# A change to a kernel

A Trainium2 kernel in raw Bass. Each change is traced through the code before it is run; then its result is given, and at the end why.

## The inputs

The reference program's inputs, by name, type and shape:

~~~text
x: float32 [8, 128, 128]
ctx_1024: float32 [8, 77, 128]
mask_1x1xSxS2_bk1: bool [1, 1, 128, 77]
L0_attn_ln_gamma: float32 [128]
L0_attn_ln_beta: float32 [128]
L0_attn_w_qkv: float32 [128, 384]
L0_attn_b_qkv: float32 [384]
L0_attn_w_out: float32 [128, 128]
L0_attn_b_out: float32 [128]
L0_xattn_Wq: float32 [128, 128]
L0_xattn_Wkv: float32 [128, 256]
L0_xattn_Wp: float32 [128, 128]
L0_xattn_bp: float32 [128]
L0_xattn_ln_g: float32 [8]
L0_xattn_ln_b: float32 [8]
L0_ffn_gate_w: float32 [8, 128]
L0_ffn_down_w: float32 [8, 64, 128]
L0_ffn_down_b: float32 [8, 64]
L0_ffn_up_w: float32 [8, 128, 64]
L0_ffn_up_b: float32 [8, 128]
L1_attn_ln_w: float32 [128]
L1_attn_ln_b: float32 [128]
L1_attn_r_w1: float32 [128, 64]
L1_attn_r_b1: float32 [64]
L1_attn_r_w2: float32 [64, 1]
L1_attn_r_b2: float32 [1]
L1_attn_Wq: float32 [128, 128]
L1_attn_bq: float32 [128]
L1_attn_Wk: float32 [128, 128]
L1_attn_bk: float32 [128]
L1_attn_Wv: float32 [128, 128]
L1_attn_bv: float32 [128]
L1_attn_Wo: float32 [128, 128]
L1_attn_bo: float32 [128]
L1_attn_in_w: float32 [128, 512]
L1_attn_conv_w: float32 [256, 4]
L1_attn_conv_b: float32 [256]
L1_attn_xproj_w: float32 [256, 40]
L1_attn_dt_w: float32 [8, 256]
L1_attn_dt_b: float32 [256]
L1_attn_A_log: float32 [256, 16]
L1_attn_Dp: float32 [256]
L1_attn_out_w: float32 [256, 128]
L1_xattn_W_q: float32 [128, 128]
L1_xattn_W_k: float32 [128, 128]
L1_xattn_W_v: float32 [128, 128]
L1_xattn_W_o: float32 [128, 128]
L1_ffn_gate_w: float32 [128, 8]
L1_ffn_Wg: float32 [8, 128, 256]
L1_ffn_Wu: float32 [8, 128, 256]
L1_ffn_Wd: float32 [8, 256, 128]
~~~

## The kernel

This version passes the check below. Parts that the changes do not touch are left out, as marked.

~~~python
from contextlib import ExitStack
import math
import numpy as np
import concourse.bass as bass
from concourse import mybir
F32 = mybir.dt.float32
BF16 = mybir.dt.bfloat16
U8 = mybir.dt.uint8
ALU = mybir.AluOpType
ACT = mybir.ActivationFunctionType
AX = mybir.AxisListType
B, T, D = 8, 128, 128
H, HD = 16, 8
G = 4
J = H // G
NU = B * G
NC = 77
VW = 32
HB = B // 2
E0, BN = 8, 64
KSEL = T // 4
TS = T - KSEL
DC, DS, DTR = 4, 16, 8
DIN = 2 * D
NH = DIN // 128
E1, IW = 8, 256
NI = IW // 128
EPS = 1e-5
MASKED = -1e30
K_PARTS = [(0, 32), (32, 64), (64, 96)] + [(n, n + 8) for n in range(96, B * H, 8)]
class Ring:
    def __init__(self, banks, full, copied, jobs):
        self.banks, self.full, self.copied, self.jobs = banks, full, copied, jobs
        self.index = {name: n for n, name in enumerate(jobs)}
        self.filled = self.emptied = 0
    def fill(self, pe, name):
        n, size = self.filled, len(self.banks)
        assert self.jobs[n] == name, (self.jobs[n], name)
        if n >= size:
            pe.wait_ge(self.copied, n - size + 1)
        self.filled += 1
        return self.banks[n % size]
    def take(self, reader, name):
        n = self.emptied
        assert self.jobs[n] == name, (self.jobs[n], name)
        reader.wait_ge(self.full, n + 1)
        self.emptied += 1
        return self.banks[n % len(self.banks)]
    def wait_copied(self, eng, *names):
        eng.wait_ge(self.copied, max(self.index[n] for n in names) + 1)
    def drain(self, pe):
        if self.filled:
            pe.wait_ge(self.copied, self.filled)
class Count:
    def __init__(self, sem):
        self.sem, self.n = sem, 0
    def then(self, ins):
        ins.then_inc(self.sem, 1)
        self.n += 1
        return self.n
# ... lines 61 to 85 left out
        self.xb_ready = sem(f"{name}_xb_ready")
ACT_JOBS = (["ctxT.0", "ctxT.1", "x0T.0", "x0T.1", "q1.0", "k1.0", "q1.1", "k1.1"]
            + ["x1T.0", "down3T", "up3T", "gate3T", "x1T.1", "k2.0", "k2.1", "q2T.0", "q2T.1"]
            + ["x2T.0"] + [f"hid.{t}.{c}" for c in range(2) for t in range(4)]
            + ["xnT.0", "xnT.1", "router.0", "router.1", "srow.0", "srow.1", "W5T", "xprojT", "Wdt.0", "Wdt.1", "k5.0", "k5.1", "v5.0", "v5.1", "xpT.0", "xpT.1"]
            + ["qa", "ka", "permT.0", "permT.1"] + [f"conv.{h}.{c}" for h in range(2) for c in range(2)]
            + [f"z.{h}.{c}" for h in range(2) for c in range(2)] + [f"delta.{h}.{c}" for h in range(2) for c in range(2)]
            + ["x4T.0", "x4T.1", "q5.0", "q5.1", "x5T.0"])
DVE_JOBS = (["v1.0", "v1.1", "kv.0", "kv.1", "kv.2", "kv.3", "q2.0", "q2.1"]
            + ["x2T.1", "logits8", "cT", "cexp", "up.0", "up.1", "scol"]
            + ["cumU", "va", "BC.0", "BC.1", "oaT", "dposA.0", "dposA.1", "dposS.0", "dposS.1", "dl.0", "dl.1", "x5T.1", "logits6"])
def build(nc, a, out):
    ctx = ExitStack()
    with ctx:
        _build(nc, ctx, a, out)
def _build(nc, ctx, a, out):
    def sb(name, shape, dt=F32):
        return ctx.enter_context(nc.sbuf_tensor(name, shape, dt))
    def sem(name):
        return ctx.enter_context(nc.semaphore(name))
    PS = ctx.enter_context(nc.psum_tensor("PS", [128, 8, 512], F32))
    ident = sb("ident", [128, 128])
    identb = sb("identb", [128, 128], BF16)
    before = sb("before", [128, 128])
    after = sb("after", [128, 128])
# ... lines 111 to 113 left out
    headmask = sb("headmask", [128, J])
# ... lines 115 to 117 left out
    earlier = sb("earlier", [8, 8, 8])
# ... lines 119 to 144 left out
    inw4 = sb("inw4", [128, 2 * DIN]); convw = sb("convw", [128, DIN, DC]); convb = sb("convb", [128, NH])
# ... lines 146 to 152 left out
    X = [sb(f"X{i}", [128, B, D]) for i in range(2)]
    XH = sb("XH", [128, B, D])
    XB = sb("XB", [128, B, D])
# ... lines 156 to 171 left out
    R = sb("R", [128, B, D]); st = sb("st", [128, B, 6]); mv = sb("mv", [128, B, 2]); ve = sb("ve", [128, B]); rstd = sb("rstd", [128, B])
# ... lines 173 to 177 left out
    aring = Ring([0, 1, 2, 3], sem("act_bank_full"), sem("act_bank_copied"), ACT_JOBS)
    dring = Ring([4, 5, 6, 7], sem("dve_bank_full"), sem("dve_bank_copied"), DVE_JOBS)
# ... lines 180 to 182 left out
    def event(name):
        if name not in ev:
            ev[name] = sem(name)
        return ev[name]
# ... lines 187 to 189 left out
    def bank4(i, p=128):
        return PS[0:p, i, :].rearrange("p (b t) -> p b t", b=4)
    x_src = a["x"].rearrange("b t d -> t b d")
    def col(ap):
        return ap.rearrange("(p o) -> p o", o=1)
    def row(ap, p=128):
        return ap.rearrange("(o n) -> o n", o=1).to_broadcast([p, ap.shape[0]])
# ... lines 197 to 233 left out
    def loaded(eng, *keys):
        for k in keys:
            eng.wait_ge(ld[k], need[k])
    def load(eng, *keys):
        for k in keys:
            for dst, src in loads[k]:
                eng.dma_start(dst, src, allow_slow_non_contiguous=True).then_inc(ld[k], 16)
    W768 = B * TS
    du = untransposed[:].rearrange("p (h n) -> p h n", h=NH)
    xc = V2full[:, 0:NH * W768].rearrange("p (h n) -> p h n", h=NH)
    zs = V2full[:, NH * W768:2 * NH * W768].rearrange("p (h n) -> p h n", h=NH)
    delta = big[:, 0:2 * W768].rearrange("p (h n) -> p h n", h=NH)
    def spare(t):
        return t[:].rearrange("p b d -> p (b d)")[:, 0:W768]
# ... lines 248 to 251 left out
    NDA, NDB, NHS, NHC = len(dA), len(dBu), len(hst), len(hC)
    kM2flat = kM2[:].rearrange("p j b n -> p (j b n)")
    Bsb = [kM2flat[:, i * W768:(i + 1) * W768] for i in range(2)]
    Csb = [kM2flat[:, 2 * W768:3 * W768], spare(XH)]
# ... lines 256 to 259 left out
    PADT = DC - 1 + T
    xpT = sb("xpT", [128, B, PADT])
# ... lines 262 to 265 left out
    pos = sb("pos", [128, B]); posa = sb("posa", [128, B])
    Perm = gt; PermT = eq
    qTa = ctxT[:].rearrange("p b t -> p (b t)")[:, 0:B * KSEL].rearrange("p (b k) -> p b k", b=B); kMa = PT[:].rearrange("p a j t -> p (a j t)")[:, 0:J * B * KSEL].rearrange("p (j b k) -> p j b k", j=J, b=B); va = R[:, 0:2, :]
    Pa = convw[:].rearrange("p n c -> p (n c)").rearrange("p (n k) -> p n k", k=KSEL)
    PaT = XB[:].rearrange("p b d -> p (b d)").rearrange("p (n k) -> p n k", k=KSEL)
    mxa = sb("mxa", [128, 2 * H]); sma = sb("sma", [128, 2 * H])
    oa, oaT = R[:, 2:4, :], R[:, 4:6, :]
    qGa = qG[:].rearrange("p i g t -> p (i g t)").rearrange("p (g b k) -> p g b k", g=G, b=B)
    Ebflat = Eb[0:96].rearrange("p a j t -> p (a j t)")
    sqb = sq[0:96].rearrange("p b d -> p (b d)").bitcast(BF16)
    BC, BC3 = Ebflat[:, 0:W768], Ebflat[:, W768:].bitcast(BF16)[:, 0:W768]
    BCh, BCm = sqb[:, 0:W768], sqb[:, W768:2 * W768]
    dpos = qc
# ... lines 279 to 290 left out
    def _(sp):
        load(sp, "x0", "a1")
        sp.wait_ge(event("upb_zero"), 1)
        load(sp, "l2", "l3", "l4", "l5", "ssm", "bc4", "g6")
        sp.wait_ge(dring.full, dring.index["dl.1"] + 1)
        sp.dma_start(Wg6, a["L1_ffn_Wg"].rearrange("e d n -> d e n")).then_inc(experts_loaded, 16)
        sp.dma_start(Wu6, a["L1_ffn_Wu"].rearrange("e d n -> d e n")).then_inc(experts_loaded, 16)
# ... lines 298 to 304 left out
    def _(pool):
        P_ = nc.gpsimd
        def step(ins):
            pool.wait_ge(pool_step.sem, pool_step.then(ins))
        def affine(t, op, pattern, multiplier=1):
            return P_.affine_select(out=t, in_=t, compare_op=op, fill=1.0, base=0, pattern=pattern,
                                    channel_multiplier=multiplier)
# ... lines 312 to 315 left out
        step(P_.memset(eps_col[:], EPS))
        affine(ident[:], ALU.not_equal, [[-1, 128]]).then_inc(const_ready, 1)
        pool.wait_ge(const_ready, 1)
        P_.memset(identb[:], 0.0)
# ... lines 320 to 336 left out
        def value_ones(*values):
            for v in values:
                ins = P_.memset(v[:, :, :, HD:VW], 0.0)
            step(ins)
            for v in values:
                ins = P_.memset(v[:, :, :, HD:HD + 1], 1.0)
            ins.then_inc(event("v_ones"), 1)
        powers = Count(ln_rstd)
        def rstds():
            for c in range(2):
                pool.wait_ge(ln_var, powers.n + 1)
                h = slice(c * HB, (c + 1) * HB)
                powers.then(P_.tensor_tensor(out=rstd[:, h], in0=ve[:, h], in1=neg_half[:], op=ALU.pow))
        def attention_pool(at, query_jobs, meanwhile={}, later=None):
            def queries(b):
                aring.wait_copied(pool, query_jobs[b // HB])
                if b >= 2:
                    pool.wait_ge(at.scores_ready, G * (b - 1))
                P_.tensor_tensor(out=qG[:, b % 2], in0=qT[:, b, :].rearrange("p (o t) -> p o t", o=1).to_broadcast([128, G, T]),
                                 in1=groupmask[:].rearrange("p (g o) -> p g o", o=1).to_broadcast([128, G, T]), op=ALU.mult)\
                    .then_inc(at.queries_ready, 1)
# ... lines 358 to 370 left out
        def wide(bias):
            return bias[:].rearrange("p (o n) -> p o n", o=1).to_broadcast([128, B, D])
# ... lines 373 to 375 left out
        def key_squares():
            dring.wait_copied(pool, "kv.3")
            P_.tensor_tensor(out=sq[0:NC], in0=qc[0:NC], in1=qc[0:NC], op=ALU.mult).then_inc(event("k_sq"), 1)
        k_parts = iter(K_PARTS)
        def key_rstds():
            if (part := next(k_parts, None)) is None:
                return
            n = slice(*part)
            pool.wait_ge(event("k_ss"), 2)
            P_.tensor_tensor(out=hr1[0:NC, n], in0=hvar[0:NC, n], in1=half_bh[0:NC, 0:n.stop - n.start], op=ALU.pow)\
                .then_inc(event("k_rstd"), 1)
        def residual1():
            loaded(pool, "x0", "x1", "a1")
            step(P_.tensor_tensor(out=XB[:], in0=X[0][:], in1=X[0][:], op=ALU.add))
            P_.tensor_tensor(out=XB[:], in0=XB[:], in1=wide(bo1), op=ALU.add).then_inc(at1.xb_ready, 1)
        def residual2():
            loaded(pool, "l2")
            P_.tensor_tensor(out=XB[:], in0=X[1][:], in1=wide(bp2), op=ALU.add).then_inc(at2.xb_ready, 1)
# ... lines 394 to 437 left out
    def _(act):
        A_ = nc.scalar.activation
        def step(ins):
            act.wait_ge(act_step.sem, act_step.then(ins))
        def copy_out(name, dst, view, func=ACT.Identity, **kw):
            A_(dst, view(aring.take(act, name)), func, **kw).then_inc(aring.copied, 1)
        def masked(name, dst, view, scale, shift):
            i = aring.take(act, name)
            for j in range(J):
                ins = A_(dst(j), view(i), ACT.Identity, scale=scale[:, j:j + 1],
                         **({"bias": shift[:, j:j + 1]} if shift is not None else {}))
            ins.then_inc(aring.copied, 1)
        def bank_full(i):
            return PS[:, i, :]
        def bank_ctx(i):
            return PS[:, i, 0:HB * NC].rearrange("p (b n) -> p b n", b=HB)
        def half(t, c):
            return t[:, c * HB:(c + 1) * HB, :]
        def attention_scalar(at, between):
            nk = at.nk
            for s in range(-1, NU + 16):
# ... lines 459 to 468 left out
                if s >= 6 and (s - 6) % G == 0 and (s - 6) // G < B:
                    b = (s - 6) // G
                    act.wait_ge(at.pv_done, G * b + G)
                    if b:
                        act.wait_ge(at.out_ready, b)
                    A_(outT[:], bank4(5 + b % 2), ACT.Copy).then_inc(at.outT_copied, 1)
                if s >= 12 and (s - 12) % G == 0 and (s - 12) // G < B:
                    b = (s - 12) // G
                    act.wait_ge(at.normedT_ready, b + 1)
                    if b >= 2:
                        act.wait_ge(at.proj_ready, b - 1)
                    A_(oNT[:, b % 2, :], PS[:, 7, 0:128], ACT.Copy).then_inc(at.normedT_copied, 1)
                if s in between:
                    between[s]()
        tables = iter(range(8))
        def table(func):
            k = next(tables)
            A_(table_out[:, k:k + 1], eps_col[:], func)
# ... lines 487 to 497 left out
        def x1_half():
            copy_out("x1T.0", half(xT, 0), bank4)
            copy_out("down3T", down3T[:], bank_full)
        def mixture_weights():
            copy_out("up3T", up3T[:], bank4)
            copy_out("gate3T", gate3T[:], lambda i: PS[:, i, 0:E0])
# ... lines 504 to 506 left out
        def key2_copies(c):
            masked(f"k2.{c}", lambda j: kM2[:, j, c * HB:(c + 1) * HB, :], bank_ctx, sc2, sh2)
        key2_copies(0)
        table(ACT.Sqrt)
        act.wait_ge(event("q_ss"), 1)
        A_(hr0[:], hss[:], ACT.Sqrt, scale=1.0 / HD, bias=eps_col[:]).then_inc(event("q_std"), 1)
        table(ACT.Exp)
        key2_copies(1)
# ... lines 515 to 517 left out
        dring.wait_copied(act, "logits8")
        A_(g8[:], g8[:], ACT.Exp).then_inc(event("gate3_exp"), 1)
        for c in range(2):
            for t in range(4):
# ... lines 522 to 540 left out
        act.wait_ge(event("small4"), 1)
        masked("ka", lambda j: kMa[:, j, :, :], lambda i: PS[:, i, 0:B * KSEL].rearrange("p (b k) -> p b k", b=B),
               headmask, mb4)
        for c in range(2):
            copy_out(f"permT.{c}", half(PermT, c), bank4)
        W384 = HB * TS
        def silu(name, dst, h, c):
            kw = {"bias": convb[:, h:h + 1]} if name == "conv" else {}
            copy_out(f"{name}.{h}.{c}", dst[:, h, c * W384:(c + 1) * W384], lambda i: PS[:, i, 0:W384], ACT.Silu, **kw)
        silu("conv", xc, 0, 0)
        act.wait_ge(event("pa_shifted"), 1)
        A_(Pa, Pa, ACT.Exp, scale=1 / math.sqrt(HD)).then_inc(event("pa_exp"), 1)
        loaded(act, "ssm")
        A_(Aneg[:], Alog[:], ACT.Exp).then_inc(event("a_exp"), 1)
        silu("conv", xc, 0, 1)
        for c in range(2):
            silu("conv", xc, 1, c)
        for h in range(NH):
            for c in range(2):
                silu("z", zs, h, c)
        for h in range(NH):
            for c in range(2):
                i = aring.take(act, f"delta.{h}.{c}")
                w = slice(c * W384, (c + 1) * W384)
                A_(sp_abs[:, h, w], PS[:, i, 0:W384], ACT.Abs, bias=dtb[:, h:h + 1])
                A_(sp_relu[:, h, w], PS[:, i, 0:W384], ACT.Relu, bias=dtb[:, h:h + 1]).then_inc(aring.copied, 1)
            act.wait_ge(aring.copied, aring.emptied)
            A_(sp_exp[:, h, :], sp_abs[:, h, :], ACT.Exp, scale=-1.0).then_inc(event("sp_exp"), 1)
        for h in range(NH):
            act.wait_ge(event("sp_exp"), h + 1)
            A_(sp_log[:, h, :], sp_exp[:, h, :], ACT.Ln, bias=1.0).then_inc(event("sp_log"), 1)
        def decay(n):
            s, h = n // NH, n % NH
            if n < NH:
                act.wait_ge(event("delta_ready"), n + 1)
            if n >= NDA:
                act.wait_ge(event("h_ready"), n - NDA + 1)
            A_(dA[n % NDA].rearrange("p (b t) -> p b t", b=B)[:, :, 1:TS],
               delta[:, h, :].rearrange("p (b t) -> p b t", b=B)[:, :, 1:TS],
               ACT.Exp, scale=Aneg[:, h, s:s + 1]).then_inc(event("dA_ready"), 1)
        for h in range(NH):
            decay(h)
        for s in range(DS):
            act.wait_ge(event("bc_ready"), s + 1)
            if s >= 2:
                act.wait_ge(event("dBu_ready"), NH * (s - 1))
            A_(Bsb[s % 2].rearrange("p (c n) -> p c n", c=2), PS[:, 4:6, 0:W384], ACT.Copy)\
                .then_inc(event("b_copied"), 1)
            if s >= 2:
                act.wait_ge(event("hC_ready"), NH * (s - 1))
            A_(Csb[s % 2].rearrange("p (c n) -> p c n", c=2), PS[:, 6:8, 0:W384], ACT.Copy)\
                .then_inc(event("c_copied"), 1)
            if s:
                for h in range(NH):
                    decay(NH * s + h)
        for c in range(2):
            copy_out(f"x4T.{c}", half(xT, c), bank4)
        for c in range(2):
            copy_out(f"q5.{c}", half(qT, c), bank4)
        attention_scalar(at5, {NU + 5: lambda: copy_out("x5T.0", half(xT, 0), bank4)})
        for k in range(E1 * NI * 2):
            if k == NI * 2:
                dring.wait_copied(act, "logits6")
                A_(aff[:], aff[:], ACT.Exp).then_inc(event("aff_exp"), 1)
            act.wait_ge(event("gate_ready"), k + 1)
            if k >= 4:
                act.wait_ge(event("hidden_ready"), k - 3)
            A_(silu6[k % 4], PS[:, k % 2, :], ACT.Silu).then_inc(event("silu_ready"), 1)
    @block.vector
    def _(dve):
        V_ = nc.vector
        def step(ins):
            dve.wait_ge(dve_step.sem, dve_step.then(ins))
        def take(name):
            return dring.take(dve, name)
        def bank_full(i, p=128, n=512):
            return PS[0:p, i, 0:n]
        def half(t, c):
            return t[:, c * HB:(c + 1) * HB, :]
        var_sent = Count(ln_var)
        def norm_stats(src, c):
            for b in range(c * HB, (c + 1) * HB):
                ins = V_.bn_stats(st[:, b, :], src[:, b, :])
            step(ins)
            for b in range(c * HB, (c + 1) * HB):
                ins = V_.bn_aggr(mv[:, b, :], st[:, b, :])
            step(ins)
            var_sent.then(V_.tensor_scalar(ve[:, c * HB:(c + 1) * HB], mv[:, c * HB:(c + 1) * HB, 1], EPS, None, ALU.add))
        def norm_apply(src, dst, done, c):
            norm_apply.taken += 1
            dve.wait_ge(ln_rstd, norm_apply.taken)
            for b in range(c * HB, (c + 1) * HB):
                ins = V_.tensor_scalar(dst[:, b, :], src[:, b, :], mv[:, b, 0:1], rstd[:, b:b + 1],
                                       ALU.subtract, ALU.mult)
            ins.then_inc(event(done), 1)
        norm_apply.taken = 0
        def centre(W, k):
            w = W.rearrange("p (h d) -> p h d", h=H)
            step(V_.tensor_reduce(wmean[:, k, :], w, axis=AX.X, op=ALU.add))
            step(V_.tensor_scalar(wmean[:, k, :], wmean[:, k, :], 1.0 / HD, None, ALU.mult))
            return V_.tensor_tensor(w, w, wmean[:, k, :].rearrange("p (h o) -> p h o", o=1).to_broadcast([128, H, HD]),
                                    ALU.subtract)
        def head_sums(rows, squares, sums):
            dve.wait_ge(event(squares), 1)
            V_.tensor_reduce(hss[0:rows], sq[0:rows].rearrange("p b (h d) -> p (b h) d", d=HD), axis=AX.X,
                             op=ALU.add).then_inc(event(sums), 1)
            dve.wait_ge(event(sums), 1)
            V_.tensor_scalar(hvar[0:rows], hss[0:rows], 1.0 / HD, EPS, ALU.mult, ALU.add).then_inc(event(sums), 1)
            dve.wait_ge(event(sums), 2)
        def head_scale(rows, rstds, done):
            V_.tensor_tensor(sq[0:rows].rearrange("p b (h d) -> p (b h) d", d=HD),
                             qc[0:rows].rearrange("p b (h d) -> p (b h) d", d=HD),
                             rstds[0:rows].rearrange("p (n o) -> p n o", o=1).to_broadcast([rows, B * H, HD]),
                             ALU.mult).then_inc(event(done), 1)
        def attention_vector(at, between):
            nk = at.nk
            def scores(u):
                return PS[:, u % 3, 0:J * nk].rearrange("p (j k) -> p j k", j=J)
            for s in range(-1, NU + 21):
                if s + 1 < NU:
                    u = s + 1
                    dve.wait_ge(at.scores_ready, u + 1)
                    if u >= 3:
                        dve.wait_ge(at.shifted, u - 2)
                    V_.tensor_reduce(mx[:, u % 3, :], scores(u), axis=AX.X, op=ALU.max).then_inc(at.max_ready, 1)
                def row_of(lag):
                    b = (s - lag) // G
                    return b if s >= lag and (s - lag) % G == 0 and b < B else None
# ... lines 669 to 715 left out
        def wide(v, shape):
            return v.rearrange("p (b o) -> p b o", o=1).to_broadcast(shape)
# ... lines 718 to 740 left out
        def weights2():
            loaded(dve, "l2")
            centre(Wq2[:], 1).then_inc(event("w2_centred"), 1)
            step(V_.tensor_reduce(dmask[:], ident[:].rearrange("p (h d) -> p d h", d=HD), axis=AX.X, op=ALU.add))
            step(V_.tensor_tensor(gbpick[:], gbrow2[:], dmask[:].rearrange("p (o d) -> p o d", o=1).to_broadcast([128, 2, HD]),
                                  ALU.mult))
            step(V_.tensor_reduce(gb2[:], gbpick[:], axis=AX.X, op=ALU.add))
            V_.tensor_scalar(sc2[:], headmask[:], gb2[:, 0:1], None, ALU.mult)
            V_.tensor_scalar(sh2[:], headmask[:], gb2[:, 1:2], None, ALU.mult).then_inc(event("small2"), 1)
        def weights5():
            loaded(dve, "l5")
            V_.tensor_scalar(maskneg[:], mask8[:], MASKED, None, ALU.mult)
            step(V_.tensor_reduce(nmasked[:], mask8[:], axis=AX.X, op=ALU.add))
            step(V_.tensor_scalar(anykey[:], nmasked[:], float(NC), None, ALU.is_lt))
        def key_variances():
            head_sums(NC, "k_sq", "k_ss")
# ... lines 757 to 811 left out
        for c in range(2):
            h = slice(c * HB, (c + 1) * HB)
            V_.tensor_tensor(half(R, c), half(X[0], c), bank4(take(f"up.{c}")), ALU.add).then_inc(dring.copied, 1)
            dve.wait_ge(dring.copied, dring.emptied)
            for b in range(c * HB, (c + 1) * HB):
# ... lines 817 to 832 left out
        aring.wait_copied(dve, "srow.1")
        V_.tensor_copy(scol[:], PS[:, take("scol"), 0:B]).then_inc(dring.copied, 1)
        dve.wait_ge(dring.copied, dring.emptied)
        V_.tensor_tensor(eq, Srow, wide(scol[:], [128, B, T]), ALU.is_equal).then_inc(event("equal_scores"), 1)
# ... lines 837 to 840 left out
        step(V_.tensor_tensor(rank[:], rank[:], ties[:], ALU.add))
        V_.tensor_scalar(unsel[:], rank[:], float(KSEL), None, ALU.is_ge).then_inc(event("unsel"), 1)
        V_.tensor_scalar(sel[:], rank[:], float(KSEL), None, ALU.is_lt)
        i = take("cumU")
# ... lines 845 to 851 left out
        loaded(dve, "l4", "ssm")
        V_.tensor_scalar(mb4[:], headmask[:], bqk4[:, 1:2], None, ALU.mult).then_inc(event("small4"), 1)
        V_.tensor_tensor(va, PS[:, take("va"), 0:256].rearrange("p (b n) -> p b n", b=2),
                         bv4[:].rearrange("p (o n) -> p o n", o=1).to_broadcast([128, 2, D]), ALU.add)\
# ... lines 856 to 866 left out
        step(V_.tensor_tensor(Pa, Pa, wide(sma[:], [128, 2 * H, KSEL]), ALU.mult))
        V_.transpose(PaT.rearrange("p n k -> p (n k)"), Pa.rearrange("p n k -> p (n k)")).then_inc(event("paT"), 1)
        W384 = HB * TS
        for c in range(2):
            V_.tensor_copy(BC[:, c * W384:(c + 1) * W384], PS[0:96, take(f"BC.{c}"), 0:W384]).then_inc(dring.copied, 1)
        dve.wait_ge(dring.copied, dring.emptied)
        step(V_.tensor_copy(BCh, BC))
# ... lines 874 to 876 left out
        V_.tensor_copy(BC3[32:64], BCm[32:64])
        V_.tensor_tensor(BC3[64:96], BC[64:96], BCm[64:96], ALU.subtract).then_inc(event("bc_parts"), 1)
        dve.wait_ge(event("a_exp"), 1)
        V_.tensor_scalar(Aneg[:], Aneg[:], -1.0, None, ALU.mult)
        for h in range(NH):
            dve.wait_ge(event("sp_exp"), h + 1)
            step(V_.tensor_scalar(sp_abs[:, h, :], sp_exp[:, h, :], 1.0, -1.0, ALU.add, ALU.add))
            step(V_.tensor_tensor(sp_abs[:, h, :], sp_exp[:, h, :], sp_abs[:, h, :], ALU.subtract))
            step(V_.tensor_tensor(sp_relu[:, h, :], sp_abs[:, h, :], sp_relu[:, h, :], ALU.add))
        for i in range(NDA):
            V_.memset(dA[i].rearrange("p (b t) -> p b t", b=B)[:, :, 0:1], 0.0)
        for h in range(NH):
            dve.wait_ge(event("sp_log"), h + 1)
            V_.tensor_tensor(delta[:, h, :], sp_log[:, h, :], sp_relu[:, h, :], ALU.add).then_inc(event("delta_ready"), 1)
        for h in range(NH):
            dve.wait_ge(event("delta_ready"), h + 1)
            V_.tensor_tensor(du[:, h, :], delta[:, h, :], xc[:, h, :], ALU.mult).then_inc(event("du_ready"), 1)
        dve.wait_ge(event("oa_ready"), 1)
        for c in range(4):
            ins = V_.tensor_copy(oa[32 * c:32 * c + 32, :, :],
                                 PS[32 * c:32 * c + 32, 4 + c, 0:256].rearrange("p (b n) -> p b n", b=2))
        ins.then_inc(event("oa_copied"), 1)
        def scan(m):
            dve.wait_ge(event("dBu_ready"), m + 1)
            dve.wait_ge(event("dA_ready"), m + 1)
            if m >= NHS:
                dve.wait_ge(event("hC_ready"), m - NHS + 1)
            V_.tensor_tensor_scan(hst[m % NHS], dA[m % NDA], dBu[m % NDB], 0.0, ALU.mult, ALU.add)\
                .then_inc(event("h_ready"), 1)
        for n in range(NH * DS):
            s, h = n // NH, n % NH
            dve.wait_ge(event("b_copied"), s + 1)
            if n < NH:
                dve.wait_ge(event("du_ready"), n + 1)
            if n >= NDB:
                dve.wait_ge(event("h_ready"), n - NDB + 1)
            V_.tensor_tensor(dBu[n % NDB], du[:, h, :], Bsb[s % 2], ALU.mult).then_inc(event("dBu_ready"), 1)
            if n >= 1:
                scan(n - 1)
        scan(NH * DS - 1)
        n = NH * DS - 1
        dve.wait_ge(event("c_copied"), DS)
        dve.wait_ge(event("h_ready"), n + 1)
        dve.wait_ge(event("hC_used"), n - NHC + 1)
        V_.tensor_tensor(hC[n % NHC], hst[n % NHS], Csb[(DS - 1) % 2], ALU.mult).then_inc(event("last_hC_ready"), 1)
        V_.tensor_copy(oaT, PS[:, take("oaT"), 0:256].rearrange("p (b t) -> p b t", b=2)).then_inc(dring.copied, 1)
        for h in range(NH):
            dve.wait_ge(event("hC_used"), NH * (DS - 1) + h + 1)
            V_.tensor_tensor(xc[:, h, :].rearrange("p (c n) -> p c n", c=2), PS[:, 2 * h:2 * h + 2, 0:W384],
                             zs[:, h, :].rearrange("p (c n) -> p c n", c=2), ALU.mult).then_inc(event("y_gated"), 1)
        loaded(dve, "bc4")
        for c in range(2):
# ... lines 929 to 932 left out
        for c in range(2):
            V_.tensor_copy(dpos[0:TS, c * HB:(c + 1) * HB, :],
                           PS[0:TS, take(f"dposS.{c}"), :].rearrange("p (b n) -> p b n", b=HB)).then_inc(dring.copied, 1)
        for c in range(2):
            i = take(f"dl.{c}")
# ... lines 938 to 943 left out
        attention_vector(at5, {})
        V_.tensor_copy(half(xT, 1), bank4(take("x5T.1"))).then_inc(dring.copied, 1)
        dve.wait_ge(at5.x_ready, B)
        for e in range(E1 + 1):
# ... lines 948 to 984 left out
    def _(pe):
        M_ = nc.tensor.matmul
        def fill(ring, name):
            return ring.fill(pe, name)
        def half(t, c):
            return t[:, c * HB:(c + 1) * HB, :]
        def flat(ap):
            return ap.rearrange("p b t -> p (b t)")
        def transposes(name, srcs, rows, cols, ring=aring):
            i = fill(ring, name)
            for k, src in enumerate(srcs):
                ins = nc.tensor.transpose(PS[0:cols, i, k * rows:(k + 1) * rows], src, ident[0:rows, 0:rows])
            ins.then_inc(ring.full, 1)
        def product(ring, name, lhsT, rhs, rows=128, cols=512):
            i = fill(ring, name)
            M_(PS[0:rows, i, 0:cols], lhsT, rhs, start=True, stop=True).then_inc(ring.full, 1)
        def row_products(ring, name, lhsTs, rhs, rows=128, width=D):
            i = fill(ring, name)
            for k, lhsT in enumerate(lhsTs):
                ins = M_(PS[0:rows, i, k * width:(k + 1) * width], lhsT, rhs, start=True, stop=True)
            ins.then_inc(ring.full, 1)
        def transposed_half(stage, c, X_, ready, per_half, ring=aring):
            pe.wait_ge(ready, per_half * (c + 1))
            transposes(f"{stage}.{c}", [X_[:, b, :] for b in range(c * HB, (c + 1) * HB)], 128, 128, ring)
        def x_transposed(stage, X_, ready, per_half):
            for c in range(2):
                transposed_half(stage, c, X_, ready, per_half)
# ... lines 1012 to 1029 left out
                def row_of(lag):
                    b = (s - lag) // G
                    return b if s >= lag and (s - lag) % G == 0 and b < B else None
# ... lines 1033 to 1085 left out
        def x1_half():
            transposed_half("x1T", 0, X[1], at1.x_ready, HB)
            loaded(pe, "l3")
            transposes("down3T", [down3[:, k, :] for k in range(4)], 128, 128)
        def mixture_weights():
            transposes("up3T", [up3[:, 2 * k:2 * k + 2, :].rearrange("p e c -> p (e c)") for k in range(4)], 128, 128)
            transposes("gate3T", [gate3[:]], E0, 128)
# ... lines 1093 to 1105 left out
        def hidden(c, ts):
            if c:
                dring.wait_copied(pe, "x2T.1")
            else:
                aring.wait_copied(pe, "x2T.0")
            for t in ts:
                product(aring, f"hid.{t}.{c}", down3T[:, t * 128:(t + 1) * 128], half(xT, c))
# ... lines 1113 to 1127 left out
        for c in range(2):
            pe.wait_ge(event("hid_scaled"), 4 * (c + 1))
            i = fill(dring, f"up.{c}")
            for b4 in range(HB):
# ... lines 1132 to 1135 left out
                ins = M_(dst, cT[:, b:b + 1].to_broadcast([128, 128]), upb3[:], start=False, stop=True)
            ins.then_inc(dring.full, 1)
        loaded(pe, "l4")
        x_transposed("xnT", XH, event("xh4"), 1)
# ... lines 1140 to 1147 left out
        for b in range(B):
            ins = nc.tensor.transpose(PS[:, i, b:b + 1], Srow[0:1, b, :], ident[0:1, 0:1])
        ins.then_inc(dring.full, 1)
        loaded(pe, "l5")
        transposes("W5T", [W5[:, k, :] for k in range(4)], 128, 128)
        loaded(pe, "ssm")
        i = fill(aring, "xprojT")
        for h in range(NH):
            ins = nc.tensor.transpose(PS[0:DTR, i, h * 128:(h + 1) * 128], xproj[:, h, 0:DTR], ident[:])
        ins.then_inc(aring.full, 1)
        aring.wait_copied(pe, "xprojT")
        for h in range(NH):
# ... lines 1160 to 1168 left out
        for c in range(2):
            i = fill(aring, f"xpT.{c}")
            for b4 in range(HB):
                ins = M_(PS[:, i, b4 * T:(b4 + 1) * T], XH[:, c * HB + b4, :], Perm[:, c * HB + b4, :], start=True, stop=True)
            ins.then_inc(aring.full, 1)
        loaded(pe, "ssm")
        pe.wait_ge(event("ssm_weights"), 1)
        aring.wait_copied(pe, "xpT.1")
        W384 = HB * TS
        chosen = xpT[:, :, DC - 1 + TS:]
# ... lines 1179 to 1181 left out
        for b in range(B):
            n, c = b // 4, b % 4
            ins = M_(PS[32 * c:32 * c + 32, i, n * D:(n + 1) * D], chosen[:, b, :], Wqkvo4[:, 2, :], start=True, stop=True)
        ins.then_inc(dring.full, 1)
        for c in range(2):
            transposes(f"permT.{c}", [Perm[:, b, :] for b in range(c * HB, (c + 1) * HB)], 128, 128)
        def conv(h, c):
            i = fill(aring, f"conv.{h}.{c}")
            for j in range(DC):
                ins = M_(PS[:, i, 0:W384], convin[:, j, 128 * h:128 * h + 128],
                         xpT[:, c * HB:(c + 1) * HB, j:j + TS], start=(j == 0), stop=(j == DC - 1))
            ins.then_inc(aring.full, 1)
        conv(0, 0)
        dring.drain(pe)
# ... lines 1196 to 1200 left out
                ins = M_(PS[32 * c:32 * c + 32, 4 + g, n * 128:(n + 1) * 128].rearrange("p (j k) -> p j k", j=J),
                         qGa[:, g, b, :], kMa[:, :, b, :], start=True, stop=True)
        ins.then_inc(event("sa_ready"), 1)
        conv(0, 1)
        for c in range(2):
            conv(1, c)
        for h in range(NH):
            for c in range(2):
                product(aring, f"z.{h}.{c}", inw4[:, DIN + 128 * h:DIN + 128 * h + 128],
                        xpT[:, c * HB:(c + 1) * HB, DC - 1:DC - 1 + TS], cols=W384)
        aring.wait_copied(pe, "conv.1.1")
        pe.wait_ge(event("pa_shifted"), 1)
        for c in range(2):
            w = slice(c * W384, (c + 1) * W384)
            i = fill(dring, f"BC.{c}")
            for h in range(NH):
                ins = M_(PS[0:96, i, 0:W384], xprojBC[:, h, :], xc[:, h, w], start=(h == 0), stop=(h == NH - 1))
            ins.then_inc(dring.full, 1)
        for h in range(NH):
            for c in range(2):
                i = fill(aring, f"delta.{h}.{c}")
                for k in range(NH):
                    ins = M_(PS[:, i, 0:W384], Wdt[:, k, 128 * h:128 * h + 128], xc[:, k, c * W384:(c + 1) * W384],
                             start=(k == 0), stop=(k == NH - 1))
                ins.then_inc(aring.full, 1)
        pe.wait_ge(event("paT"), 1)
        dring.drain(pe)
        for n in range(2):
            for hh in range(H):
                g, j = hh // J, hh % J
                for c in range(4):
                    r = slice(32 * c, 32 * c + 32)
                    ins = M_(PS[r, 4 + c, n * D + hh * HD:n * D + (hh + 1) * HD], PaT[r, 8 * g + 4 * n + j, :],
                             va[r, n, hh * HD:(hh + 1) * HD], start=True, stop=True)
        ins.then_inc(event("oa_ready"), 1)
        aring.drain(pe)
        for h in range(NH):
            for c in range(2):
                M_(PS[:, 2 * h + c, 0:W384], diagD[:, h, :], xc[:, h, c * W384:(c + 1) * W384], start=True, stop=False)
        pe.wait_ge(event("oa_copied"), 1)
        pe.wait_ge(event("bc_parts"), 1)
        def spread(s):
            if s:
                pe.wait_ge(event("b_copied"), s)
                pe.wait_ge(event("c_copied"), s)
            for k in range(2):
                for c in range(2):
                    ins = M_(PS[:, 4 + 2 * k + c, 0:W384], part_pick[:, DS * k + s:DS * k + s + 1].to_broadcast([96, 128]),
                             BC3[:, c * W384:(c + 1) * W384], start=True, stop=True)
            ins.then_inc(event("bc_ready"), 1)
        def accumulate(s):
            for h in range(NH):
                n = NH * s + h
                if n < NH * DS - 1:
                    pe.wait_ge(event("hC_ready"), n + 1)
                else:
                    pe.wait_ge(event("last_hC_ready"), 1)
                for c in range(2):
                    ins = M_(PS[:, 2 * h + c, 0:W384], ident[:], hC[n % NHC][:, c * W384:(c + 1) * W384], start=False,
                             stop=(s == DS - 1))
                ins.then_inc(event("hC_used"), 1)
        for s in range(DS):
            spread(s)
            if s >= 2:
                accumulate(s - 2)
        accumulate(DS - 2)
        pe.wait_ge(event("b_copied"), DS)
        pe.wait_ge(event("c_copied"), DS)
        i = fill(dring, "oaT")
        for n in range(2):
            ins = nc.tensor.transpose(PS[:, i, n * 128:(n + 1) * 128], oa[:, n, :], ident[:])
        ins.then_inc(dring.full, 1)
        accumulate(DS - 1)
        dring.wait_copied(pe, "oaT")
        for c in range(2):
            i = fill(dring, f"dposA.{c}")
            for b4 in range(HB):
                ins = M_(PS[TS:T, i, b4 * D:(b4 + 1) * D], oaT[:, c, 32 * b4:32 * b4 + 32], Wqkvo4[:, 3, :],
                         start=True, stop=True)
            ins.then_inc(dring.full, 1)
        pe.wait_ge(event("y_gated"), NH)
        for c in range(2):
            i = fill(dring, f"dposS.{c}")
            for b4 in range(HB):
                b = c * HB + b4
                for h in range(NH):
                    ins = M_(PS[0:TS, i, b4 * D:(b4 + 1) * D], xc[:, h, b * TS:(b + 1) * TS], outw4[:, h, :],
                             start=(h == 0), stop=(h == NH - 1))
            ins.then_inc(dring.full, 1)
        for c in range(2):
            dring.wait_copied(pe, f"dposS.{c}")
            i = fill(dring, f"dl.{c}")
            for b4 in range(HB):
                b = c * HB + b4
                ins = M_(PS[:, i, b4 * D:(b4 + 1) * D], PermT[:, b, :], dpos[:, b, :], start=True, stop=True)
            ins.then_inc(dring.full, 1)
        x_transposed("x4T", X[0], event("x4"), 1)
        for c in range(2):
            aring.wait_copied(pe, f"x4T.{c}")
            product(aring, f"q5.{c}", W5T[:, 0, :], half(xT, c))
        def gate_up(e, c):
            for i in range(NI):
                n = e * NI * 2 + NI * c + i
                if n >= 2:
                    pe.wait_ge(event("silu_ready"), n - 1)
                M_(PS[:, n % 2, :], Wg6[:, e, i * 128:(i + 1) * 128], half(xT, c), start=True, stop=True)\
                    .then_inc(event("gate_ready"), 1)
                if n >= 2:
                    pe.wait_ge(event("hidden_ready"), n - 1)
                M_(PS[:, 2 + n % 2, :], Wu6[:, e, i * 128:(i + 1) * 128], half(xT, c), start=True, stop=True)\
                    .then_inc(event("up_ready"), 1)
        def first_expert():
            pe.wait_ge(experts_loaded, 3 * 16)
            aring.drain(pe)
            gate_up(0, 0)
        pe.wait_ge(event("v_ones"), 3)
        attention_tensor(at5, {NU + 5: lambda: transposed_half("x5T", 0, X[1], at5.x_ready, HB), NU + 9: first_expert})
        loaded(pe, "g6")
        transposed_half("x5T", 1, X[1], at5.x_ready, HB, dring)
        dring.wait_copied(pe, "x5T.1")
        gate_up(0, 1)
        row_products(dring, "logits6", [xT[:, b, :] for b in range(B)], gate6[:], width=E1)
        def down(e):
            for c in range(2):
                if 2 * e + c >= 4:
                    pe.wait_ge(event("summed"), B * (e - 2) + HB * (c + 1))
                pe.wait_ge(event("hidden_ready"), NI * 2 * (e + 1))
                for b4 in range(HB):
                    b = c * HB + b4
                    for i in range(NI):
                        ins = M_(PS[:, 4 + (2 * e + c) % 4, b4 * D:(b4 + 1) * D], hidE[e % 2][:, i, b * T:(b + 1) * T],
                                 Wd6[:, NI * e + i, :], start=(i == 0), stop=(i == NI - 1))
                ins.then_inc(event("down_ready"), 1)
# ... lines 1334 to 1340 left out
_INS = [
# ... lines 1342 to 1350 left out
_SHAPE = (B, T, D)
def kernel(**inputs):
# ... lines 1353 to 1356 left out
    for name in _INS:
# ... lines 1358 to 1361 left out
        args[name] = nc.dram_tensor(f"in_{name}", x.shape, mybir.dt.from_np(x.dtype), kind="ExternalInput").ap()
    out = nc.dram_tensor("out_x", _SHAPE, F32, kind="ExternalOutput").ap()
# ... lines 1364 to 1366 left out
~~~

## The check

Each version is built for the chip and then run in the instruction-level simulator with its race detector on. The run must end, and the outputs must be finite and agree with the reference within bounds. A version can fail by a data race, a semaphore race, a deadlock, NaN or inf, wrong values, a read of memory that it has not written, or a refusal by the build. The simulator fills memory that was never written with NaN and refuses most reads of bytes that still belong to an earlier tile.

## Change 1, to the kernel above

~~~diff
--- before.py
+++ after.py
@@ -89,11 +89,11 @@
             + ["x2T.0"] + [f"hid.{t}.{c}" for c in range(2) for t in range(4)]
             + ["xnT.0", "xnT.1", "router.0", "router.1", "srow.0", "srow.1", "W5T", "xprojT", "Wdt.0", "Wdt.1", "k5.0", "k5.1", "v5.0", "v5.1", "xpT.0", "xpT.1"]
             + ["qa", "ka", "permT.0", "permT.1"] + [f"conv.{h}.{c}" for h in range(2) for c in range(2)]
-            + [f"z.{h}.{c}" for h in range(2) for c in range(2)] + [f"delta.{h}.{c}" for h in range(2) for c in range(2)]
+            + [f"delta.{h}.{c}" for h in range(2) for c in range(2)] + [f"z.{h}.{c}" for h in range(2) for c in range(2)]
             + ["x4T.0", "x4T.1", "q5.0", "q5.1", "x5T.0"])
 DVE_JOBS = (["v1.0", "v1.1", "kv.0", "kv.1", "kv.2", "kv.3", "q2.0", "q2.1"]
             + ["x2T.1", "logits8", "cT", "cexp", "up.0", "up.1", "scol"]
-            + ["cumU", "va", "BC.0", "BC.1", "oaT", "dposA.0", "dposA.1", "dposS.0", "dposS.1", "dl.0", "dl.1", "x5T.1", "logits6"])
+            + ["cumU", "va", "BC.0", "BC.1", "dposA.0", "dposA.1", "dposS.0", "dposS.1", "dl.0", "dl.1", "x5T.1", "logits6"])
 def build(nc, a, out):
     ctx = ExitStack()
     with ctx:
@@ -269,7 +269,8 @@
     Pa = convw[:].rearrange("p n c -> p (n c)").rearrange("p (n k) -> p n k", k=KSEL)
     PaT = XB[:].rearrange("p b d -> p (b d)").rearrange("p (n k) -> p n k", k=KSEL)
     mxa = sb("mxa", [128, 2 * H]); sma = sb("sma", [128, 2 * H])
-    oa, oaT = R[:, 2:4, :], R[:, 4:6, :]
+    oaT = R[:, 4:6, :]
+    oa_heads = Pa
     qGa = qG[:].rearrange("p i g t -> p (i g t)").rearrange("p (g b k) -> p g b k", g=G, b=B)
     Ebflat = Eb[0:96].rearrange("p a j t -> p (a j t)")
     sqb = sq[0:96].rearrange("p b d -> p (b d)").bitcast(BF16)
@@ -544,20 +545,17 @@
         for c in range(2):
             copy_out(f"permT.{c}", half(PermT, c), bank4)
         W384 = HB * TS
-        def silu(name, dst, h, c):
-            kw = {"bias": convb[:, h:h + 1]} if name == "conv" else {}
-            copy_out(f"{name}.{h}.{c}", dst[:, h, c * W384:(c + 1) * W384], lambda i: PS[:, i, 0:W384], ACT.Silu, **kw)
-        silu("conv", xc, 0, 0)
+        def conv_silu(h, c):
+            copy_out(f"conv.{h}.{c}", xc[:, h, c * W384:(c + 1) * W384], lambda i: PS[:, i, 0:W384], ACT.Silu,
+                     bias=convb[:, h:h + 1])
+        conv_silu(0, 0)
         act.wait_ge(event("pa_shifted"), 1)
         A_(Pa, Pa, ACT.Exp, scale=1 / math.sqrt(HD)).then_inc(event("pa_exp"), 1)
         loaded(act, "ssm")
         A_(Aneg[:], Alog[:], ACT.Exp).then_inc(event("a_exp"), 1)
-        silu("conv", xc, 0, 1)
-        for c in range(2):
-            silu("conv", xc, 1, c)
-        for h in range(NH):
-            for c in range(2):
-                silu("z", zs, h, c)
+        conv_silu(0, 1)
+        for c in range(2):
+            conv_silu(1, c)
         for h in range(NH):
             for c in range(2):
                 i = aring.take(act, f"delta.{h}.{c}")
@@ -569,6 +567,9 @@
         for h in range(NH):
             act.wait_ge(event("sp_exp"), h + 1)
             A_(sp_log[:, h, :], sp_exp[:, h, :], ACT.Ln, bias=1.0).then_inc(event("sp_log"), 1)
+        for h in range(NH):
+            for c in range(2):
+                copy_out(f"z.{h}.{c}", zs[:, h, c * W384:(c + 1) * W384], lambda i: PS[:, i, 0:W384], ACT.Copy)
         def decay(n):
             s, h = n // NH, n % NH
             if n < NH:
@@ -578,21 +579,24 @@
             A_(dA[n % NDA].rearrange("p (b t) -> p b t", b=B)[:, :, 1:TS],
                delta[:, h, :].rearrange("p (b t) -> p b t", b=B)[:, :, 1:TS],
                ACT.Exp, scale=Aneg[:, h, s:s + 1]).then_inc(event("dA_ready"), 1)
-        for h in range(NH):
-            decay(h)
+        def copy_spread(s, ready, copied, bank, dst):
+            act.wait_ge(event(ready), s + 1)
+            A_(dst[s % 2].rearrange("p (c n) -> p c n", c=2), PS[:, bank:bank + 2, 0:W384], ACT.Copy)\
+                .then_inc(event(copied), 1)
         for s in range(DS):
-            act.wait_ge(event("bc_ready"), s + 1)
             if s >= 2:
                 act.wait_ge(event("dBu_ready"), NH * (s - 1))
-            A_(Bsb[s % 2].rearrange("p (c n) -> p c n", c=2), PS[:, 4:6, 0:W384], ACT.Copy)\
-                .then_inc(event("b_copied"), 1)
+            copy_spread(s, "b_ready", "b_copied", 4, Bsb)
+            if s == 0:
+                for h in range(NH):
+                    decay(h)
             if s >= 2:
                 act.wait_ge(event("hC_ready"), NH * (s - 1))
-            A_(Csb[s % 2].rearrange("p (c n) -> p c n", c=2), PS[:, 6:8, 0:W384], ACT.Copy)\
-                .then_inc(event("c_copied"), 1)
+            copy_spread(s, "c_ready", "c_copied", 6, Csb)
             if s:
                 for h in range(NH):
                     decay(NH * s + h)
+        A_(zs[:], zs[:], ACT.Silu).then_inc(event("z_ready"), 1)
         for c in range(2):
             copy_out(f"x4T.{c}", half(xT, c), bank4)
         for c in range(2):
@@ -892,10 +896,12 @@
             dve.wait_ge(event("delta_ready"), h + 1)
             V_.tensor_tensor(du[:, h, :], delta[:, h, :], xc[:, h, :], ALU.mult).then_inc(event("du_ready"), 1)
         dve.wait_ge(event("oa_ready"), 1)
-        for c in range(4):
-            ins = V_.tensor_copy(oa[32 * c:32 * c + 32, :, :],
-                                 PS[32 * c:32 * c + 32, 4 + c, 0:256].rearrange("p (b n) -> p b n", b=2))
-        ins.then_inc(event("oa_copied"), 1)
+        for n in range(2):
+            ins = V_.tensor_tensor(oa_heads[:, 16 * n:16 * n + 16, :].rearrange("p (c j) q -> p c j q", c=4),
+                                   PS[:, 6 + n, :].rearrange("p (c j q) -> p c j q", c=4, j=J),
+                                   headmask[:].rearrange("p (a j b) -> p a j b", a=1, b=1).to_broadcast([128, 4, J, KSEL]),
+                                   ALU.mult)
+        ins.then_inc(event("oa_masked"), 1)
         def scan(m):
             dve.wait_ge(event("dBu_ready"), m + 1)
             dve.wait_ge(event("dA_ready"), m + 1)
@@ -919,7 +925,9 @@
         dve.wait_ge(event("h_ready"), n + 1)
         dve.wait_ge(event("hC_used"), n - NHC + 1)
         V_.tensor_tensor(hC[n % NHC], hst[n % NHS], Csb[(DS - 1) % 2], ALU.mult).then_inc(event("last_hC_ready"), 1)
-        V_.tensor_copy(oaT, PS[:, take("oaT"), 0:256].rearrange("p (b t) -> p b t", b=2)).then_inc(dring.copied, 1)
+        V_.tensor_reduce(oaT.rearrange("p n (c q) -> p (n c) q", c=4), oa_heads.rearrange("p (b j) q -> p b q j", j=J),
+                         axis=AX.X, op=ALU.add).then_inc(event("oaT_ready"), 1)
+        dve.wait_ge(event("z_ready"), 1)
         for h in range(NH):
             dve.wait_ge(event("hC_used"), NH * (DS - 1) + h + 1)
             V_.tensor_tensor(xc[:, h, :].rearrange("p (c n) -> p c n", c=2), PS[:, 2 * h:2 * h + 2, 0:W384],
@@ -1204,10 +1212,6 @@
         conv(0, 1)
         for c in range(2):
             conv(1, c)
-        for h in range(NH):
-            for c in range(2):
-                product(aring, f"z.{h}.{c}", inw4[:, DIN + 128 * h:DIN + 128 * h + 128],
-                        xpT[:, c * HB:(c + 1) * HB, DC - 1:DC - 1 + TS], cols=W384)
         aring.wait_copied(pe, "conv.1.1")
         pe.wait_ge(event("pa_shifted"), 1)
         for c in range(2):
@@ -1223,31 +1227,34 @@
                     ins = M_(PS[:, i, 0:W384], Wdt[:, k, 128 * h:128 * h + 128], xc[:, k, c * W384:(c + 1) * W384],
                              start=(k == 0), stop=(k == NH - 1))
                 ins.then_inc(aring.full, 1)
+        for h in range(NH):
+            for c in range(2):
+                product(aring, f"z.{h}.{c}", inw4[:, DIN + 128 * h:DIN + 128 * h + 128],
+                        xpT[:, c * HB:(c + 1) * HB, DC - 1:DC - 1 + TS], cols=W384)
         pe.wait_ge(event("paT"), 1)
         dring.drain(pe)
         for n in range(2):
-            for hh in range(H):
-                g, j = hh // J, hh % J
-                for c in range(4):
-                    r = slice(32 * c, 32 * c + 32)
-                    ins = M_(PS[r, 4 + c, n * D + hh * HD:n * D + (hh + 1) * HD], PaT[r, 8 * g + 4 * n + j, :],
-                             va[r, n, hh * HD:(hh + 1) * HD], start=True, stop=True)
+            for c in range(4):
+                r = slice(32 * c, 32 * c + 32)
+                for g in range(G):
+                    ins = M_(PS[32 * g:32 * g + 32, 6 + n, c * 128:(c + 1) * 128].rearrange("p (j q) -> p j q", j=J),
+                             va[r, n, 32 * g:32 * g + 32], PaT[r, 8 * g + 4 * n:8 * g + 4 * n + 4, :], start=True, stop=True)
         ins.then_inc(event("oa_ready"), 1)
         aring.drain(pe)
         for h in range(NH):
             for c in range(2):
                 M_(PS[:, 2 * h + c, 0:W384], diagD[:, h, :], xc[:, h, c * W384:(c + 1) * W384], start=True, stop=False)
-        pe.wait_ge(event("oa_copied"), 1)
         pe.wait_ge(event("bc_parts"), 1)
         def spread(s):
-            if s:
-                pe.wait_ge(event("b_copied"), s)
-                pe.wait_ge(event("c_copied"), s)
-            for k in range(2):
+            for k, (copied, ready) in enumerate((("b_copied", "b_ready"), ("c_copied", "c_ready"))):
+                if s:
+                    pe.wait_ge(event(copied), s)
+                elif k:
+                    pe.wait_ge(event("oa_masked"), 1)
                 for c in range(2):
                     ins = M_(PS[:, 4 + 2 * k + c, 0:W384], part_pick[:, DS * k + s:DS * k + s + 1].to_broadcast([96, 128]),
                              BC3[:, c * W384:(c + 1) * W384], start=True, stop=True)
-            ins.then_inc(event("bc_ready"), 1)
+                ins.then_inc(event(ready), 1)
         def accumulate(s):
             for h in range(NH):
                 n = NH * s + h
@@ -1264,14 +1271,10 @@
             if s >= 2:
                 accumulate(s - 2)
         accumulate(DS - 2)
+        accumulate(DS - 1)
         pe.wait_ge(event("b_copied"), DS)
         pe.wait_ge(event("c_copied"), DS)
-        i = fill(dring, "oaT")
-        for n in range(2):
-            ins = nc.tensor.transpose(PS[:, i, n * 128:(n + 1) * 128], oa[:, n, :], ident[:])
-        ins.then_inc(dring.full, 1)
-        accumulate(DS - 1)
-        dring.wait_copied(pe, "oaT")
+        pe.wait_ge(event("oaT_ready"), 1)
         for c in range(2):
             i = fill(dring, f"dposA.{c}")
             for b4 in range(HB):
~~~

### Trace

1. Hunks in order.
- Job lists: `z.*` moves after `delta.*` in `ACT_JOBS`; `oaT` leaves `DVE_JOBS`.
- Views: `oa` goes; `oa_heads = Pa` (bytes of `convw`, [128, 32, 32]); `oaT` stays `R[:, 4:6, :]`.
- ACT: `conv_silu` replaces `silu`; the z Silu copies go.
- ACT: z copied with `ACT.Copy` into `zs` after the Ln.
- ACT: `copy_spread`, `bc_ready` split into `b_ready` and `c_ready`; `decay(0..1)` moves; in-place Silu on `zs` increments `z_ready`.
- DVE: masked multiply from banks 6, 7 into `oa_heads`, `oa_masked`.
- DVE: reduce into `oaT`, `oaT_ready`; wait on `z_ready`.
- PE: z products move after delta.
- PE: attention product rewritten into banks 6, 7; `spread` rewritten.
- PE: `oaT` transposes go; `accumulate(DS - 1)` moves up.

2. Ring order. PE fills conv, delta, z; ACT takes conv, delta, z; both agree with the list. `ACT_JOBS` before conv holds 8+9+1+8+16+4 = 46 jobs, so conv is 46..49, delta 50..53, z 54..57 on banks 2, 3, 0, 1. `z.0.0` needs `copied` ≥ 51, given by the Relu of `delta.0.0`, which depends only on earlier PE work. `aring.drain(pe)` needs 58, the z copies, which follow Ln and need nothing later from PE. No cycle here. In the DVE ring `BC.0`, `BC.1` are 16, 17; `dposA.0` becomes 18, bank 4 + 2 = 6, and `dposS.1` is 21, bank 5. Those fills follow `b_copied` ≥ 16 and `c_copied` ≥ 16, so ACT is out of banks 4..7. `dring.index["dl.1"]` is computed from the list and follows.

3. Does the new product compute the right thing? lhsT `va[r, n, 32g:32g+32]` is [32 keys, 32 columns]; rhs `PaT[r, 8g+4n:8g+4n+4, :]` is [32 keys, 4, 32]; the output is [32, 4, 32]. Partition p = 32g + m is value column p, of head p // 8 = 4g + m // 8. Keeping only j = m // 8 and summing over j gives the transposed attention output, [d, query], with batch 4n + c. The lines that fill `headmask` are left out; its printed use is as the per-partition head selector of `kMa` against `qGa[:, g]`, which is the same selection. `oa_heads` index 16n + 4c + j, read back as `(b j)` with b = 4n + c, matches `oaT` as `(n c) q`, and `oaT[:, c, 32*b4:32*b4+32]` reads batch 4c + b4. The arithmetic agrees. Every matmul has `start=True, stop=True` on its own columns; clearing bits leaves neighbouring data, and nothing accumulates. All 512 columns and 128 partitions of banks 6 and 7 get written.

4. Which tile and bank does each of those matmuls use? The row tile comes from the operands' start partition, 32c; the column tile from the output's, 32g.
- n=0, c=0, g=0..3: row tile 0, bank 6, quadrants 0..3, columns 0:128.
- n=0, c=1, g=0: row tile 32, bank 6, quadrant 0, columns 128:256.
- n=0, c=2, g=2: row tile 64, bank 6, quadrant 2, columns 256:384.
- n=1, c=3, g=3: row tile 96, bank 7, quadrant 3, columns 384:512.
So each bank × quadrant receives four writes from four different row tiles. The removed loop wrote `PS[r, 4 + c, ...]`: one bank per row tile.

5. Is anything between (c=0, g=0) and (c=1, g=0)? They are four instructions apart, and the loop body holds no `wait_ge` and no increment; only the last matmul increments `oa_ready`. The Trainium skill, "TensorE: Matmul & The Clock Gate", says matmuls start and end in program order, but also that matmuls on distinct row groups run concurrently, starting about 4 ns apart. Four starts span some 16 ns, far less than the streaming of 128 columns. The Trainium skill, "PSUM — Partial Sum Buffer", says different column tiles may share a bank, different row tiles may not at the same time and software must synchronise them; two such writes of one tiling mode into one bank × quadrant raise the collision error at 4 or more fp32 columns per matmul, disjoint columns notwithstanding. The g loop alone is the legal case; the c loop is the forbidden one. This is a PSUM bank conflict with no closing line, and it arises from the instruction stream itself on every schedule.

6. Banks 6 and 7 otherwise. Before the product, `dring.drain(pe)` covers the ring jobs and `pa_shifted` covers the score reads. DVE reads after `oa_ready` ≥ 1. `spread(0)`, k=0, writes banks 4, 5 while DVE reads 6, 7: different banks. k=1 waits on `oa_masked` ≥ 1 before overwriting 6, 7. The multiply has one PSUM input and one SBUF broadcast, which is legal. For s=1..15, `b_copied` ≥ s and `c_copied` ≥ s guard each pair, and ACT waits `b_ready`, `c_ready` ≥ s + 1; each reaches 16.

7. `oa_heads` over `Pa`. The last reader is `V_.transpose(PaT, Pa)`, which increments `paT`; PE waits on `paT` before `oa_ready`, and DVE waits on `oa_ready`. Closed by that chain. The later reduce has no direct DVE wait on `oa_masked`, but PE waits on it before `c_ready` 1, ACT before `c_copied`, and DVE waits `c_copied` ≥ 16 ahead of the reduce. `oaT` is read by PE after `oaT_ready`.

8. `zs`. The copies increment `aring.copied` to 58; PE drains to 58 before `spread(0)`; ACT waits `b_ready` ≥ 1 long before the in-place Silu. DVE reads after `z_ready`. Ordered.

9. `Aneg`. `V_.tensor_scalar(Aneg...)` precedes the `step` waits and `delta_ready`, which `decay(0)` still awaits at its new place; that wait is unchanged.

10. Scan loop cycles. s=0: ACT copies B, then `decay(0)` waits `delta_ready`, which needs only `sp_log`. DVE reaches `oa_masked` after `du`, independent of the spread. s=2: `dBu_ready` ≥ 2, `hC_ready` ≥ 2 come from state 0, whose copies and decays are issued. At the end `accumulate(15)` waits `last_hC_ready`, needing `c_copied` 16, `h_ready` 32 and an earlier `hC_used`, all produced before. `oaT_ready` precedes DVE's `z_ready` wait, and ACT's Silu follows `decay(31)` with no wait. The Pool lines producing `hC_ready` are left out. No deadlock in the printed lines. The number of new event semaphores is small.

11. Weighing. Ring order, values, buffer reuse and the scan waits all close. The open fault is step 5: unsynchronised TensorE writes from row tiles 0, 32, 64, 96 into the same quadrants of bank 6, then bank 7. It comes before any output is formed. Whether the race detector models concurrency across row tiles, the Trainium skill does not say, which leaves some room for a pass. The forecast is a data race as a PSUM bank conflict, first at n=0, c=1, g=0.

Verdict before the run: it fails with a data race (chance of passing: 22 in 100).

### Result

The version failed with a data race.

~~~text
PsumBankConflict: PSUM bank conflict (core 0): PE WRITE(PS) and the earlier PE WRITE(PS) both use PSUM bank 6, partitions 0-31, and nothing orders them: the earlier instruction is PE instruction #941 and engine PE is only synchronized with PE instructions through #936. PSUM collision: two Tensor Engine matmuls from different row tiles (stationary operands at SBUF partitions 0 and 32, tiling mode 32x32) write the same PSUM bank quadrant (partitions 0-31 and 0-31) without ordering. The PE array runs different row tiles of one tiling mode concurrently; on trn2 this is NRT error 1004 (PSUM_COLLISION) at 4 or more fp32 columns per matmul and silently wrong sums at 1-2 columns.
Prior Instruction I-4757 :  PE Matmult wait:S[dve_bank_copied]>=19 out=[dt.float32@PS_set+3072:[[4096, 32], [1, 128]]] in=[dt.float32@XB_set:[[1024, 32], [1, 128]], dt.float32@R_set:[[1024, 32], [1, 32]]] start_tensor_calc=True stop_tensor_calc=True tile_size=(32, 32) tile_position=(0, 0) 
Current Instruction I-4761 :  PE Matmult out=[dt.float32@PS_set+3200:[[4096, 32], [1, 128]]] in=[dt.float32@XB_set+32768:[[1024, 32], [1, 128]], dt.float32@R_set+32768:[[1024, 32], [1, 32]]] start_tensor_calc=True stop_tensor_calc=True tile_size=(32, 32) tile_position=(32, 0) 
~~~

## Trying a fix

Step 5 found this. Instructions I-4757 at PS_set+3072 and I-4761 at PS_set+3200 are n=0, g=0 for c=0 and c=1, bank 6, partitions 0-31. A repair must make each row tile wait for the previous one. Waits keep banks 4 and 5 free for `spread(0)`.

~~~diff
--- before.py
+++ after.py
@@ -896,5 +896,5 @@
             dve.wait_ge(event("delta_ready"), h + 1)
             V_.tensor_tensor(du[:, h, :], delta[:, h, :], xc[:, h, :], ALU.mult).then_inc(event("du_ready"), 1)
-        dve.wait_ge(event("oa_ready"), 1)
+        dve.wait_ge(event("oa_ready"), 8)
         for n in range(2):
             ins = V_.tensor_tensor(oa_heads[:, 16 * n:16 * n + 16, :].rearrange("p (c j) q -> p c j q", c=4),
@@ -1237,8 +1237,10 @@
             for c in range(4):
                 r = slice(32 * c, 32 * c + 32)
+                if c:
+                    pe.wait_ge(event("oa_ready"), 4 * n + c)
                 for g in range(G):
                     ins = M_(PS[32 * g:32 * g + 32, 6 + n, c * 128:(c + 1) * 128].rearrange("p (j q) -> p j q", j=J),
                              va[r, n, 32 * g:32 * g + 32], PaT[r, 8 * g + 4 * n:8 * g + 4 * n + 4, :], start=True, stop=True)
-        ins.then_inc(event("oa_ready"), 1)
+                ins.then_inc(event("oa_ready"), 1)
         aring.drain(pe)
         for h in range(NH):
~~~

Each c now ends in an increment and every later c of the same bank waits for 4n + c, so writes from different row tiles are ordered. From n=0 to n=1 the bank changes. The eight increments match the DVE wait. PE waits only on its own earlier work, so no cycle arises. What remains is a hidden reuse race: the left-out views `dA`, `dBu`, `hst` or `hC` may share `convw`, `xpT` or `inw4`, whose lives the change lengthens. Chance of passing: 77 in 100.

The patched version passed the check.

The pass confirms that the waits between row tiles close the conflict, and shows no further fault from the hidden reuse that the forecast guessed at in left-out lines; the patched version was not run on a chip. It cures the fault. It gives up overlap between row tiles within one bank. "A repair must make each row tile wait" is false: an output at bank `4 + c` would do, with the masked multiply reading it there and `spread(0)` waiting for `oa_masked` before bank 4.

## Why change 1 failed

The rule comes from the Trainium skill, "PSUM — Partial Sum Buffer": matmuls from different row tiles of one tiling mode must not write one bank quadrant without synchronisation, even at different columns.

The original kernel was protected by `PS[r, 4 + c, ...]`, one bank per row tile.

A chip would be harmed: the skill page measured error 1004 at 4 or more fp32 columns, and these write 128 (chip not run).

The trace in hindsight. Steps 4 and 5 decided it.

Step 2 miscounts the DVE ring. "`BC.0`, `BC.1` are 16, 17" is false: 15 jobs precede `cumU`, so they are 17 and 18. "`dposA.0` becomes 18, bank 4 + 2 = 6" is false: 19, bank 7. "`dposS.1` is 21, bank 5" is false: 22, bank 6. The verdict does not depend on these.

Step 11's doubt is settled: the detector models row tiles. Steps 3 (`headmask`), 6 (score reads) and 10 (`hC_ready`) rested on left-out lines. The patched version keeps the operands, banks and mask of step 3 and passed, which bears out its arithmetic.

To carry over. When a change remaps the PSUM outputs of row-tiled matmuls, list for each matmul its operands' start partition and its output bank and quadrant. Two matmuls from different row tiles of one tiling mode may not write one bank quadrant unordered: give them separate banks, or put a wait or an explicit drain between them; separate columns do not help.
